# A change to a kernel

A Trainium2 kernel in Tile for eight cores. Each change is traced through the code before it is run; then its result is given, and at the end why.

## The inputs

From the reference program:

~~~python
kernel_name = 'mk_xattn_ffn_d2_seqx_r8_2c94a7'
~~~

The reference program's inputs, by name, type and shape, before any split over the cores:

~~~text
x: bfloat16 [32, 128, 128]
ctx_1024: bfloat16 [32, 128, 128]
L0_xattn_Wq: bfloat16 [128, 128]
L0_xattn_bq: bfloat16 [128]
L0_xattn_Wk: bfloat16 [128, 128]
L0_xattn_bk: bfloat16 [128]
L0_xattn_Wv: bfloat16 [128, 128]
L0_xattn_bv: bfloat16 [128]
L0_xattn_Wo: bfloat16 [128, 128]
L0_xattn_bo: bfloat16 [128]
L0_ffn_clip_x: bfloat16 [1]
L0_ffn_clip_down: bfloat16 [1]
L0_ffn_w_gate: bfloat16 [352, 128]
L0_ffn_w_up: bfloat16 [352, 128]
L0_ffn_w_down: bfloat16 [128, 352]
L1_xattn_Wq: bfloat16 [128, 128]
L1_xattn_Wk: bfloat16 [128, 128]
L1_xattn_Wv: bfloat16 [128, 128]
L1_xattn_bv: bfloat16 [128]
L1_xattn_Wo: bfloat16 [128, 128]
L1_xattn_bo: bfloat16 [128]
L1_ffn_gate_w: bfloat16 [16, 128]
L1_ffn_expert_bias: bfloat16 [16]
L1_ffn_w1: bfloat16 [16, 128, 128]
L1_ffn_w2: bfloat16 [16, 128, 128]
L1_ffn_w3: bfloat16 [16, 128, 128]
L1_ffn_sw1: bfloat16 [128, 128]
L1_ffn_sw2: bfloat16 [128, 128]
L1_ffn_sw3: bfloat16 [128, 128]
~~~

## The kernel

This version passes the check below. Parts that the changes do not touch are left out, as marked.

~~~python
import numpy as np
import ml_dtypes
import concourse.bass as bass
import concourse.tile as tile
from concourse import mybir
BF = mybir.dt.bfloat16
F32 = mybir.dt.float32
I8 = mybir.dt.int8
I32 = mybir.dt.int32
F16 = mybir.dt.float16
AF = mybir.ActivationFunctionType
ALU = mybir.AluOpType
AX = mybir.AxisListType
GROUPS = [list(range(8))]
MASKED = -1.0e30
def input_shard_spec():
    cores = ("core_a", "core_b", "hbm")
    return {"x": (cores, None, None), "ctx_1024": (cores, None, None)}
def kernel(tc, ins, outs):
    nc = tc.nc
    out = outs[0]
    V, S, G, T, SY = nc.vector, nc.scalar, nc.gpsimd, nc.tensor, nc.sync
# ... lines 23 to 40 left out
    with es:
        cp = es.enter_context(tc.sbuf_pool(name="const", bufs=1))
        wk = es.enter_context(tc.sbuf_pool(name="work", bufs=2))
        dp = es.enter_context(tc.tile_pool(name="dram", bufs=1, space=bass.MemoryType.DRAM))
        pa = es.enter_context(tc.psum_pool(name="pa", bufs=2))
        pc = es.enter_context(tc.psum_pool(name="pc", bufs=1))
        pb = es.enter_context(tc.psum_pool(name="pb", bufs=2))
        tiles = {}
        def sb(shape, dt, name):
            if name not in tiles:
                tiles[name] = cp.tile(shape, dt, name=name)
            return tiles[name]
        def big():
            return pa.tile([128, 2, 512], F32, name="big")
        def alt(shape):
            return pc.tile(shape, F32, name="alt")
        def rt(shape):
            return pc.tile(shape, F32, name="rt")
        def misc(dt=F32, shape=None):
            return pb.tile(shape or [128, 512], dt, name="misc")
        def after(later, earlier):
            tc.add_manual_dep(later.ins, earlier.ins.name, mybir.DependencyInfo(mybir.DependencyClass.NoSync, mybir.DependencyReason.DATA), reason="table order")
        last_pe = [None]
        def heat(n, bank=None):
            if tiles.get("again"):
                return
            if not n:
                return
            ps = {None: lambda: rt([128, 512]), 1: lambda: big()[:, 0, :], 2: lambda: alt([128, 512])}[bank]()
            for _ in range(n):
                a = T.matmul(ps[:] if bank != 1 else ps, ones[:], ones[:].unsqueeze(1).to_broadcast([128, 4, 128]),
                             start=True, stop=True)
                note(a)
        def note(a):
            if last_pe[0] is not None and not tiles.get("again"):
                after(a, last_pe[0])
            last_pe[0] = a
            return a
        chains = {}
        def seq(a, eng=V):
            if eng in chains and not tiles.get("again"):
                after(a, chains[eng])
            chains[eng] = a
            return a
        xb = sb([128, 4, 128], BF, "xb")
        cb = sb([128, 4, 128], BF, "cb")
        wa = sb([128, 4, 128], BF, "wa")
        K = sb([128, cst.shape[1]], BF, "K")
        IDF = sb([128, 128], F32, "IDF")
        waT = sb([128, 8, 128], BF, "waT")
        names = ["L0_xattn_Wq", "L0_xattn_Wk", "L0_xattn_Wv", "L0_xattn_Wo",
                 "L1_xattn_Wq", "L1_xattn_Wk", "L1_xattn_Wv", "L1_xattn_Wo"]
        def ldw(eng, j):
            if j < 4:
                eng.dma_start(out=wa[:, j, :], in_=ins[names[j]][:, :])
            else:
                eng.dma_start_transpose(out=waT[:, j, :], in_=ins[names[j]][:, :])
        SY.dma_start(out=xb[:], in_=ins["x"].rearrange("b s d -> s b d"))
        IC = sb([128, 256], BF, "IC")
        S.dma_start(out=IC[:], in_=ctr_bf[:, :])
        SY.dma_start(out=cb[:], in_=ins["ctx_1024"].rearrange("b s d -> s b d"))
        ldw(S, 1)
        S.preload_act_table_set("natural_log_exp_and_others")
        ldw(SY, 0)
        ldw(SY, 2)
# ... lines 106 to 111 left out
        G.dma_start(out=clip[:, 0:1], in_=ins["L0_ffn_clip_x"][:].unsqueeze(0))
        G.dma_start(out=clip[:, 1:2], in_=ins["L0_ffn_clip_down"][:].unsqueeze(0))
        ebr = sb([1, 16], BF, "ebr")
        G.dma_start(out=ebr[:], in_=ins["L1_ffn_expert_bias"][:].unsqueeze(0))
        CH = [(0, 128), (128, 128), (256, 96)]
# ... lines 117 to 141 left out
        for z_, c_ in ((qz, 1.0), (kz, -4.0 * np.sqrt(8.0))):
            V.memset(z_[:, :, :, 24:32], 0.0)
            V.memset(z_[:, :, :, 24:25], float(c_))
        eps = sb([128, 1], F32, "eps")
        V.memset(eps[:], 1e-5)
        def transpose_group(srcs, dst, eng, tag="misc", noted=False):
            f32 = srcs[0].dtype == F32
            if tag == "big":
                ps = big()[:, 0, :]
            else:
                pool_ = {"misc": pb, "rt": pc}[tag]
                ps = pool_.tile([128, 512 if f32 else 1024], F32 if f32 else BF, name=tag)
            o = 0
            noted = noted or tiles.get("noting")
            for s_ in srcs:
                w = s_.shape[0]
                a = T.transpose(ps[:s_.shape[1], o:o + w], s_, IDF[:w, :w] if f32 else ident[:w, :w])
                if noted:
                    note(a)
                o += w
            if eng is S:
                return S.copy(dst, ps[:dst.shape[0], :o])
            return V.tensor_copy(dst, ps[:dst.shape[0], :o])
        def layernorm(src, dst, b):
            st = wk.tile([128, 6], F32, name="ln_st")
            mv = wk.tile([128, 2], F32, name="ln_mv")
            rs = wk.tile([128, 1], F32, name="ln_rs")
            V.bn_stats(st[:], src[:, b, :])
            V.bn_aggr(mv[:], st[:])
            S.activation(rs[:], mv[:, 1:2], AF.Ln, bias=eps[:], scale=1.0)
            last = S.activation(rs[:], rs[:], AF.Exp, scale=-0.5)
            V.tensor_scalar(dst[:, b, :], src[:, b, :], mv[:, 0:1], rs[:], ALU.subtract, ALU.mult)
            return last
        warm = pb.tile([128, 512], F32, name="misc")
        for _ in range(6):
            T.matmul(warm[:], ones[:], ones[:].unsqueeze(1).to_broadcast([128, 4, 128]), start=True, stop=True)
        mv = sb([128, 4, 2], F32, "mv0")
        rs0 = sb([128, 4], F32, "rs0")
        nrs = sb([128, 4], F32, "nrs")
        for b in range(4):
            st = wk.tile([128, 6], F32, name="ln_st")
            V.bn_stats(st[:], xb[:, b, :])
            V.bn_aggr(mv[:, b, :], st[:])
        xT = sb([128, 512], BF, "xT0b")
        tiles["noting"] = True
        seq(transpose_group([xb[:, b, :] for b in range(4)], xT[:], S), S)
        cT = sb([128, 512], BF, "cT")
        seq(transpose_group([cb[:, b, :] for b in range(4)], cT[:], S, tag="rt"), S)
        seq(S.activation(rs0[:], mv[:, :, 1], AF.Ln, bias=eps[:], scale=1.0), S)
        seq(S.activation(rs0[:], rs0[:], AF.Exp, scale=-0.5), S)
        seq(transpose_group([wa[:, j, :] for j in range(3)], waT[:, 0:3, :].rearrange("p a b -> p (a b)"), V))
        yk = big()
# ... lines 194 to 203 left out
        wqc = sb([128, 2, 128], BF, "wqc")
        seq(S.copy(wqc[:, 0, :], wc[:]), S)
        seq(V.tensor_tensor(wqc[:, 1, :], wc[:], wqc[:, 0, :], ALU.subtract))
        for b in range(4):
            for n_ in range(2):
                note(T.matmul(yk[:, 0, b * 128:(b + 1) * 128], xT[:, b * 128:(b + 1) * 128], wqc[:, n_, :],
                              start=(n_ == 0), stop=(n_ == 1)))
        vp = alt([128, 512])
# ... lines 212 to 218 left out
        def halves(src, dst, b0, b1, second, low):
            sv = src.rearrange("p b (h d) -> p b h d", h=16)
            hi = dst[:, b0:b1, :, 0:8]
            seq(S.copy(hi, sv), S)
            last_dup[0] = G.tensor_copy(dst[:, b0:b1, :, second:second + 8], hi)
            return lambda: seq(V.tensor_tensor(dst[:, b0:b1, :, low:low + 8], sv, hi, ALU.subtract))
        def padded(src, dst, b, tag, eng):
            z = src[:].rearrange("p b (g j) c -> p b g (j c)", g=4)
            return seq(transpose_group([z[:, b, g, :] for g in range(4)], dst[:, b, :, :].rearrange("p g t -> p (g t)"),
                                       eng, tag=tag), eng)
        kp = sb([128, 4, 4, 128], BF, "kp")
        qp = sb([128, 4, 4, 128], BF, "qp")
# ... lines 231 to 235 left out
        def queries(b):
            seq(V.scalar_tensor_tensor(q0f[:, b, :], yk[:, 0, b * 128:(b + 1) * 128], rs0[:, b:b + 1], wb[:, 0, :],
                                       ALU.mult, ALU.add))
        DK = float(1.0 / np.sqrt(8.0))
        outs0, probs0, maxs0, scores0, ats0 = {}, {}, {}, {}, {}
        def score0(n, true_max, s2=None, warm=0):
            b, u = divmod(n, 2)
            if u == 0:
                probs0[b] = wk.tile([128, 4, 4, 128], F16, name="pr0", bufs=3)
                if true_max:
                    maxs0[b] = wk.tile([128, 4, 4], BF, name="nm")
            if true_max:
                nm = maxs0[b]
                s1 = big()
# ... lines 250 to 254 left out
                V.tensor_reduce(nm[:, 2 * u:2 * u + 2, :], s1[:].rearrange("p j (g k) -> p j g k", g=4),
                                AX.X, ALU.max, negate=True)
            s2 = s2 or big()
            scores0[n] = s2
            for _ in range(0 if true_max else warm):
                note(T.matmul(s2[:, 0, :], ones[:], ones[:].unsqueeze(1).to_broadcast([128, 4, 128]),
                              start=True, stop=True))
            if true_max:
                for j2 in range(2):
                    for g in range(4):
# ... lines 265 to 267 left out
            for g in range(4):
                for j2 in range(2):
                    pp = slice(64 * u + 32 * j2, 64 * u + 32 * j2 + 32)
                    note(T.matmul(s2[:, j2, g * 128:(g + 1) * 128], kp[pp, b, g, :], qp[pp, b, g, :],
                                  start=not true_max, stop=True, skip_group_check=true_max))
        def exp0(n):
            b, u = divmod(n, 2)
            seq(S.activation(probs0[b][:, 2 * u:2 * u + 2, :, :].rearrange("p j g q -> p j (g q)"),
                             scores0[n][:], AF.Exp, scale=DK), S)
        def sum0(n):
            b, u = divmod(n, 2)
            pr = probs0[b]
            if u == 0:
                outs0[b] = (rt if b % 2 else alt)([128, 16, 9])
            o = outs0[b]
            for h in range(16):
                if (h % 4) // 2 != u:
                    continue
                ph = pr[:, h % 4, h // 4, :]
                note(T.matmul(o[:, h, :], ph, va0[:, b, h, 0:9], start=True, stop=False, skip_group_check=True))
                note(T.matmul(o[:, h, 0:8], ph, va0[:, b, h, 9:17], start=False, stop=True, skip_group_check=True))
        first = big()
        for _ in range(3):
            note(T.matmul(first[:, 0, :], ones[:], ones[:].unsqueeze(1).to_broadcast([128, 4, 128]),
                          start=True, stop=True))
        lowk0 = halves(kps[:, 0:2, :], kz, 0, 2, 8, 16)
        seq(S.copy(wb[:, 0, :], wbp[:, 0:128]), S)
        lowk0()
        queries(0)
# ... lines 297 to 300 left out
        queries(1)
        seq(S.copy(va0[:, :, :, 0:8], vps), S)
        lowq1 = halves(q0f[:, 1:2, :], qz, 1, 2, 16, 8)
        padded(qz, qp, 0, "rt", S)
# ... lines 305 to 307 left out
        lowq1()
        score0(0, False, first, warm=2)
        padded(kz, kp, 1, "misc", V)
        lowq = halves(q0f[:, 2:4, :], qz, 2, 4, 16, 8)
# ... lines 312 to 320 left out
        exp0(2)
        score0(3, False, warm=1)
        exp0(3)
        score0(4, False, warm=1)
        exp0(4)
        padded(kz, kp, 3, "misc", V)
        padded(qz, qp, 3, "rt", V)
        seq(S.copy(wb[:, 1:3, :].rearrange("p a b -> p (a b)"), wbp[:, 128:384]), S)
        sum0(0)
        wof = sb([128, 128], F32, "wof")
        last_va = seq(transpose_group([wa[:, 3, :]], wof[:], V))
        tiles["noting"] = False
        x1 = sb([128, 4, 128], F32, "x1")
        xs = sb([128, 4, 128], F32, "xs")
        a = G.tensor_tensor(xs[:], xb[:], wb[:, 1:2, :].to_broadcast([128, 4, 128]), ALU.add)
        after(a, last_dup[0])
        rcs = sb([128, 4, 16, 1], F32, "rcs")
# ... lines 338 to 344 left out
        def safe(l, lo, hi, behind=None):
            c = wk.tile([128, 2], F32, name="ck")
            for n_, op in enumerate((ALU.add, ALU.min)):
                a = V.tensor_reduce(c[:, n_:n_ + 1], rcs[:].rearrange("p b h o -> p (b h o)"), AX.X, op)
                if behind is not None:
                    after(a, behind)
            V.tensor_scalar(c[:, 0:1], c[:, 0:1], 1.0 / lo, None, ALU.is_le)
            last_safe[0] = V.scalar_tensor_tensor(okc[:, l, :], c[:, 1:2], 1.0 / hi, c[:, 0:1], ALU.is_ge, ALU.mult)
# ... lines 353 to 368 left out
        def finish(l, b, o, resid, dst):
            D = F32 if l == 0 else BF
            rc = rcs[:, b, :, :]
            V.reciprocal(rc, o[:, :, 8:9])
            at = wk.tile([128, 16, 8], D, name=f"at{l}")
            V.tensor_tensor(at[:], o[:, :, 0:8], rc.to_broadcast([128, 16, 8]), ALU.mult)
            atT = wk.tile([128, 128], D, name=f"atT{l}")
            last_t[0] = transpose_group([at[:].rearrange("p h d -> p (h d)")], atT[:], S)
            y = misc()
            last_y[0] = T.matmul(y[:, 0:128], atT[:], wof[:] if l == 0 else waT[:, 7, :], start=True, stop=True)
            V.tensor_tensor(dst[:, b, :], y[:, 0:128], resid[:, b, :], ALU.add)
        xn1 = sb([128, 4, 128], F32, "xn1")
        red = []
        held = [None]
        last_ln = [None]
        table = [None]
        mxs = sb([128, 4], F32, "mxs")
        def divide0(b):
            o = outs0[b]
            rc = rcs[:, b, :, :]
            seq(V.reciprocal(rc, o[:, :, 8:9]))
            ats0[b] = wk.tile([128, 16, 8], F32, name="at0")
            seq(V.tensor_tensor(ats0[b][:], o[:, :, 0:8], rc.to_broadcast([128, 16, 8]), ALU.mult))
        def turn0(b, tag="misc"):
            at, atT = ats0[b], wk.tile([128, 128], F32, name="atT0")
            seq(transpose_group([at[:].rearrange("p h d -> p (h d)")], atT[:], S, tag=tag, noted=True), S)
            ats0[b] = atT
        def close0(b):
            y = misc()
            note(T.matmul(y[:, 0:128], ats0[b][:], wof[:], start=True, stop=True))
            seq(V.tensor_tensor(x1[:, b, :], y[:, 0:128], xs[:, b, :], ALU.add))
        def stats0(b):
            st = wk.tile([128, 6], F32, name="ln_st")
            seq(V.bn_stats(st[:], x1[:, b, :]))
            return lambda: seq(V.bn_aggr(mv[:, b, :], st[:]))
        xc = sb([128, 4, 128], F32, "xc")
        def centre0(b):
            seq(S.activation(xc[:, b, :], x1[:, b, :], AF.Identity, scale=-1.0, bias=mv[:, b, 0:1]), S)
        def max0(b):
            seq(V.tensor_reduce(mxs[:, b:b + 1], xc[:, b, :], AX.X, ALU.max, apply_absolute_value=True))
        def scale0():
            seq(S.activation(rs0[:], mv[:, :, 1], AF.Ln, bias=eps[:], scale=1.0), S)
            last_ln[0] = seq(S.activation(rs0[:], rs0[:], AF.Exp, scale=-0.5), S)
            mx = sb([128, 4], F32, "mx0")
            seq(V.tensor_tensor(mx[:], mxs[:], rs0[:], ALU.mult))
            seq(V.tensor_reduce(mxs[:, 0:1], mx[:], AX.X, ALU.max))
        def norm0():
            V.tensor_scalar(nrs[:], rs0[:], -1.0, None, ALU.mult)
            V.tensor_tensor(xn1[:], xc[:], nrs[:].unsqueeze(2).to_broadcast([128, 4, 128]), ALU.mult)
        def prep_ffn():
# ... lines 419 to 425 left out
            V.tensor_scalar(q0[:], wmx[:], 1.0 / 127.0, None, ALU.mult)
            V.scalar_tensor_tensor(q1[:], q0[:], -128.0, wmx[:], ALU.mult, ALU.add)
            V.tensor_tensor(q1[:], q1[:], q0[:], ALU.add)
            V.scalar_tensor_tensor(wsc[:], q1[:], 1.0 / 127.0, q0[:], ALU.mult, ALU.add)
            V.scalar_tensor_tensor(q1[:], wsc[:], -128.0, wmx[:], ALU.mult, ALU.add)
            V.tensor_tensor(q1[:], q1[:], wsc[:], ALU.add)
            V.scalar_tensor_tensor(q0[:], wsc[:], 2.0 ** -18, q1[:], ALU.mult, ALU.add)
            V.tensor_scalar(q0[:], q0[:], 0.0, -2.0, ALU.is_lt, ALU.mult)
            V.scalar_tensor_tensor(q0[:], q1[:], 0.0, q0[:], ALU.not_equal, ALU.add)
            V.tensor_scalar(q0[:], q0[:], 2.0 ** -20, 1.0, ALU.mult, ALU.add)
            V.reciprocal(winv[:], wsc[:])
            V.tensor_tensor(winv[:], winv[:], q0[:], ALU.mult)
# ... lines 438 to 449 left out
            cf = sb([1, 2], F32, "cf")
            S.activation(cf[:], clip[:], AF.Exp, scale=-1.0)
            V.tensor_scalar(cf[:], cf[:], 1.0, 127.0, ALU.add, ALU.mult)
            V.reciprocal(cf[:], cf[:])
            cfr = sb([1, 2, 128], F32, "cfr")
# ... lines 455 to 457 left out
        def prep_ffn_t():
            wqb = tiles["wqb"]
            wqT = sb([128, 2, 3, 128], BF, "wqT")
            transpose_group([wqb[:, j, c, :] for j in range(2) for c in range(3)],
                            wqT[:].rearrange("p j c i -> p (j c i)"), V, tag="rt", noted=True)
        def prep_ffn_d():
            wdb = tiles["wdb"]
            wdT = sb([128, 3, 128], BF, "wdT")
            ps = pc.tile([128, 3, 128], BF, name="rt")
            for c, (o_, w) in enumerate(CH):
                note(T.transpose(ps[:w, c, :], wdb[:, o_:o_ + w], ident))
            V.tensor_copy(wdT[:, 0:2, :], ps[:, 0:2, :])
            V.tensor_copy(wdT[:96, 2, :], ps[:96, 2, :])
        def prep_rows():
            ps = rt([128, 512])
            note(T.transpose(ps[0:1, 0:128], tiles["wsc"][:, 6:7], IDF[:, 0:128]))
            note(T.matmul(ps[:, 128:144], gw[:], ident[:16, :16], start=True, stop=True))
            note(T.matmul(ps[:, 256:272], ones[0:1, :], ebr[:], start=True, stop=True))
            sdr = sb([1, 128], F32, "sdr")
            after(S.copy(sdr[:], ps[0:1, 0:128]), last_ln[0])
            gwT = sb([128, 16], F32, "gwT")
            after(S.copy(gwT[:], ps[:, 128:144]), last_ln[0])
            eb = sb([128, 1, 16], F32, "eb")
            after(S.copy(eb[:, 0, :], ps[:, 256:272]), last_ln[0])
        def prep_ffn_s():
            ps = rt([128, 512])
            note(T.matmul(ps[:, 0:128], onesf[:], tiles["sdr"][:], start=True, stop=True))
            sdb = sb([128, 128], F32, "sdb")
            S.copy(sdb[:], ps[:, 0:128])
        va1 = sb([128, 4, 16, 9], BF, "va1")
        G.memset(va1[:], 1.0)
        def prep_attn1():
            kk = big()
            note(T.matmul(kk[:, 0, :], waT[:, 5, :], cT[:], start=True, stop=True))
            ps = alt([128, 512])
            for b in range(4):
                sl = ps[:, b * 128:(b + 1) * 128]
                note(T.matmul(sl, ones[0:1, :], rows[:, 4, :], start=True, stop=False))
                note(T.matmul(sl, cT[:, b * 128:(b + 1) * 128], waT[:, 6, :], start=False, stop=True))
            return kk, ps
        def copy_attn1(kk, ps):
            ktz = sb([128, 4, 512], BF, "ktz")
            for g in range(4):
                after(S.activation(ktz[:, g, :], kk[:, 0, :], AF.Copy, scale=mf[:, 4 + g:5 + g]), table[0])
            after(S.copy(va1[:, :, :, 0:8], ps.rearrange("p (b h d) -> p b h d", b=4, h=16)), table[0])
        def prep_max1():
            kt = sb([128, 512], BF, "kt")
            ps = rt([128, 512])
            T.matmul(ps[:], waT[:, 5, :], cT[:], start=True, stop=True)
            V.tensor_copy(kt[:], ps[:])
            kb = sb([128, 4, 512], BF, "kb")
            for m in range(4):
                V.tensor_scalar(kb[:, m, :], kt[:], mf[:, m:m + 1], None, ALU.mult)
        def global_scale(mx, which, meanwhile):
            m1 = sb([1, 1], F32, f"gm{which}")
            allm = sb([1, 8, 1], F32, f"ga{which}")
            with tc.collective(replica_groups=GROUPS, shared_outs=[allm[:]], sems=1) as cc:
# ... lines 515 to 517 left out
                V.tensor_reduce(m1[:], ps[0:1, 0:128], AX.X, ALU.max)
                if which == 0 and not tiles.get("again"):
                    tc.no_sync_barrier()
                inc = cc.remote_dma_broadcast_einops(allm[:], m1[:], remote_sem=recv, repeat="R p f -> S p R f")
                cc.wait_inc(recv, inc, acquire=[allm[:]])
            meanwhile()
            ps = misc()
            note(T.matmul(ps[:, 0:8], tiles["cfr"][:, which, :], allm[:].rearrange("p r f -> p (r f)"),
                          start=True, stop=True))
            if which == 1:
# ... lines 528 to 533 left out
        gDs = [dp.tile([16, 256], BF, name=f"gD{h}") for h in range(2)]
        def hold_sends():
            allm = sb([1, 8, 1], F32, "ga0")
            for a in (V.tensor_copy(allm[0:1, 0:4, :], waT[0:1, 4:8, 0:1]),
                      V.tensor_copy(allm[0:1, 0:6, 0].rearrange("p (a b) -> p a b", a=3), wmT[0:1, :, 0:17:16, 0])):
                after(a, held[0])
        def body(true_max):
            if true_max:
                for n in range(10):
                    if n < 8:
                        score0(n, true_max)
                        exp0(n)
                    if n >= 2:
                        sum0(n - 2)
                    if n in (3, 5, 7, 9):
# ... lines 549 to 554 left out
                        max0(b)
            else:
                score0(5, False, warm=2)
                exp0(5)
                sum0(1)
                divide0(0)
                sum0(2)
                score0(6, False, warm=1)
                exp0(6)
                turn0(0)
                sum0(3)
                divide0(1)
                score0(7, False, warm=1)
                exp0(7)
                sum0(4)
# ... lines 570 to 600 left out
            scale0()
            if not true_max:
                safe(0, 2.0 ** -11, 2.0 ** 15, behind=chains[V])
                prep_ffn()
                prep_rows()
            table[0] = S.preload_act_table_set("silu_and_others")
            after(table[0], last_ln[0])
            def first_wait():
                norm0()
                if true_max:
                    prep_max1()
                    return
                copy_attn1(*kv1)
                prep_ffn_t()
            sx, ix = global_scale(mxs[:, 0:1], 0, first_wait)
            wqT, wsc = tiles["wqT"], tiles["wsc"]
            sw = wsc[:, 0:6].rearrange("p (j c) -> p j c", j=2)
            xq8 = sb([128, 4, 128], I8, "xq8")
# ... lines 619 to 621 left out
            xqT = sb([128, 512], BF, "xqT")
            transpose_group([xqb[:, b, :] for b in range(4)], xqT[:], V, noted=True)
            if not true_max:
                prep_ffn_d()
            sgu = sb([128, 2, 3], F32, "sgu")
# ... lines 627 to 630 left out
            for c, (o_, w) in enumerate(CH):
                gp = big()
                for j in range(2):
                    note(T.matmul(gp[:w, j, :], wqT[:, j, c, :w], xqT[:], start=True, stop=True))
                if c == 1 and not true_max:
                    prep_ffn_s()
                si = wk.tile([128, 512], F32, name="si")
                last_silu = S.activation(si[:w, :], gp[:w, 0, :], AF.Silu, scale=sgu[:w, 0, c:c + 1])
                V.scalar_tensor_tensor(hf[:w, c, :], gp[:w, 1, :], sgu[:w, 1, c:c + 1], si[:w, :], ALU.mult, ALU.mult)
                V.tensor_reduce(hm[:w, c:c + 1], hf[:w, c, :], AX.X, ALU.max, apply_absolute_value=True)
            pre = S.preload_act_table_set("natural_log_exp_and_others")
            after(pre, last_silu)
            mh = sb([128, 1], F32, "mh")
            V.tensor_reduce(mh[:], hm[:], AX.X, ALU.max)
            sh, ih = global_scale(mh[:], 1, lambda: heat(3))
            wdT, sdb = tiles["wdT"], tiles["sdb"]
            ktz, gwT, eb = (tiles[n] for n in ("ktz", "gwT", "eb"))
            kb = tiles.get("kb")
            hq8 = sb([128, 3, 512], I8, "hq8")
            hqb = sb([128, 3, 512], BF, "hqb")
# ... lines 651 to 658 left out
            y2 = [alt([128, 2, 128])[:], big()[:, 0, 0:256].rearrange("p (b d) -> p b d", b=2)]
            for h in range(2):
                tk = slice(256 * h, 256 * h + 256)
                for c, (o_, w) in enumerate(CH):
                    V.tensor_scalar(hq8[:w, c, tk], hf[:w, c, tk], ih[:w, :], None, ALU.mult)
                    (G.tensor_copy if c == 1 else S.copy)(hqb[:w, c, tk], hq8[:w, c, tk])
                for b in (2 * h, 2 * h + 1):
                    for c, (o_, w) in enumerate(CH):
                        note(T.matmul(y2[h][:, b - 2 * h, :], hqb[:w, c, b * 128:(b + 1) * 128], wdT[:w, c, :],
                                      start=(c == 0), stop=(c == 2)))
            for h in range(2):
                tk = slice(256 * h, 256 * h + 256)
                bb = slice(2 * h, 2 * h + 2)
                V.tensor_tensor(x2[:, bb, :], y2[h], sds[:].unsqueeze(1).to_broadcast([128, 2, 128]), ALU.mult)
                V.tensor_tensor(x2[:, bb, :], x2[:, bb, :], x1[:, bb, :], ALU.add)
                G.tensor_tensor(xr[:, bb, :], x2[:, bb, :], wb[:, 2:3, :].to_broadcast([128, 2, 128]), ALU.add)
                for i in range(2):
                    layernorm(x2, xn2, 2 * h + i)
                heat(0 if h else 5)
                transpose_group([xn2[:, 2 * h + i, :] for i in range(2)], xT2[:, tk], V, noted=True)
                ps = misc(shape=[128, 256])
                note(T.matmul(ps[:], waT[:, 4, :], xT2[:, tk], start=True, stop=True))
                heat(2 if h else 0)
                V.tensor_copy(qt[:, tk], ps[:])
                for m in range(4):
                    if m % 2:
                        S.activation(qb[:, m, tk], qt[:, tk], AF.Copy, scale=mf[:, m:m + 1])
                    else:
                        V.tensor_scalar(qb[:, m, tk], qt[:, tk], mf[:, m:m + 1], None, ALU.mult)
            x3 = sb([128, 4, 128], F32, "x3")
            xn3 = sb([128, 4, 128], F32, "xn3")
            mqk = K[:, 136:264].unsqueeze(1).to_broadcast([128, 4, 128])
            mkq = K[:, 264:392].unsqueeze(1).to_broadcast([128, 4, 128])
            m01 = K[:, 392:520].unsqueeze(1).to_broadcast([128, 8, 128])
            last_rs = [None]
            order = {}
            gates = {}
            x3p = sb([128, 2, 2, 128], F32, "x3p")
            probs1, maxs1, outs1, ats1, halves1 = {}, {}, {}, {}, {}
            mv1 = sb([128, 4, 2], F32, "mv1")
            rs1 = sb([128, 4], F32, "rs1")
            def score1(n, true_max, warm=0):
                b, u = divmod(n, 2)
                tk = slice(b * 128, (b + 1) * 128)
                if u == 0:
                    probs1[b] = wk.tile([128, 4, 4, 128], BF, name="pr1", bufs=3)
                    if true_max:
                        maxs1[b] = wk.tile([128, 4, 4], BF, name="nm")
                if true_max:
                    nm = maxs1[b]
                    s1 = big()
                    for r2 in range(2):
                        T.matmul(s1[:, r2, :], ident, mqk, start=True, stop=False)
                    for r2 in range(2):
                        pp = slice(64 * u + 32 * r2, 64 * u + 32 * r2 + 32)
                        T.matmul(s1[:, r2, :], qt[pp, tk], kb[pp, :, tk], start=False, stop=True)
                    V.tensor_reduce(nm[:, 2 * u:2 * u + 2, :], s1[:].rearrange("p r (m k) -> p r m k", m=4),
                                    AX.X, ALU.max, negate=True)
                s2 = big()
                for _ in range(0 if true_max else warm):
                    note(T.matmul(s2[:, 0, :], ones[:], ones[:].unsqueeze(1).to_broadcast([128, 4, 128]),
                                  start=True, stop=True))
                on_pe = true_max or n in (0, 1, 6, 7)
                for r2 in range(2 if on_pe else 0):
                    a = T.matmul(s2[:, r2, :], ident, mkq, start=True, stop=False, skip_group_check=True)
                    if n > 1:
                        note(a)
                    for m in range(4 if true_max else 0):
                        T.matmul(s2[:, r2, m * 128:(m + 1) * 128],
                                 nm[:, 2 * u + r2, m:m + 1].to_broadcast([128, 128]), ident,
                                 start=False, stop=False, skip_group_check=True)
                for r2 in range(2):
                    note(T.matmul(s2[:, r2, :], ktz[:, 2 * u + r2, tk], qb[:, :, tk], start=not on_pe, stop=True,
                                  skip_group_check=True))
                half = probs1[b][:, 2 * u:2 * u + 2, :, :].rearrange("p r m q -> p (r m) q")
                seq(S.activation(half.rearrange("p a q -> p (a q)"),
                                 s2[:].rearrange("p r x -> p (r x)"), AF.Exp, scale=DK), S)
                if not on_pe:
                    a = (G if n == 5 else V).tensor_tensor(half, half, m01, ALU.mult)
                    if n != 5:
                        seq(a)
            def sum1(n):
                b, u = divmod(n, 2)
                if u == 0:
                    outs1[b] = (rt if b == 1 else alt)([128, 16, 9])
                for h in range(8 * u, 8 * u + 8):
                    note(T.matmul(outs1[b][:, h, :], probs1[b][:, h // 4, h % 4, :], va1[:, b, h, :],
                                  start=True, stop=True))
            def divide1(b):
                o, rc = outs1[b], rcs[:, b, :, :]
                seq(V.reciprocal(rc, o[:, :, 8:9]))
                ats1[b] = wk.tile([128, 16, 8], BF, name="at1")
                seq(V.tensor_tensor(ats1[b][:], o[:, :, 0:8], rc.to_broadcast([128, 16, 8]), ALU.mult))
            def turn1(b):
                at, atT = ats1[b], wk.tile([128, 128], BF, name="atT1")
                seq(transpose_group([at[:].rearrange("p h d -> p (h d)")], atT[:], S, noted=True), S)
                ats1[b] = atT
            def close1(b):
                y = misc()
                last_y[0] = note(T.matmul(y[:, 0:128], ats1[b][:], waT[:, 7, :], start=True, stop=True))
                seq(V.tensor_tensor(x3[:, b, :], y[:, 0:128], xr[:, b, :], ALU.add))
                for i in range(2):
                    SY.dma_start(out=x3p[64 * (b % 2):64 * (b % 2) + 64, b // 2, i, :], in_=x3[i:128:2, b, :])
                st = wk.tile([128, 6], F32, name="ln_st")
                seq(V.bn_stats(st[:], x3[:, b, :]))
                seq(V.bn_aggr(mv1[:, b, :], st[:]))
            def scale1(b):
                rs = rs1[:, b:b + 1]
                seq(S.activation(rs, mv1[:, b, 1:2], AF.Ln, bias=eps[:], scale=1.0), S)
                seq(S.activation(rs, rs, AF.Exp, scale=-0.5), S)
            def root1(b):
                rs, va, t = rs1[:, b:b + 1], sb([128, 4], F32, "va4")[:, b:b + 1], sb([128, 4], F32, "nt4")[:, b:b + 1]
                V.tensor_scalar(va, mv1[:, b, 1:2], 1e-5, None, ALU.add)
                V.tensor_scalar(rs.bitcast(I32), va.bitcast(I32), -0.5, float(0x5f3759df), ALU.mult, ALU.add)
                for _ in range(3):
                    V.scalar_tensor_tensor(t, rs, va, rs, ALU.mult, ALU.mult)
                    V.tensor_scalar(t, t, -0.5, 1.5, ALU.mult, ALU.add)
                    V.tensor_tensor(rs, rs, t, ALU.mult)
            def norm1(b):
                return V.tensor_scalar(xn3[:, b, :], x3[:, b, :], mv1[:, b, 0:1], rs1[:, b:b + 1],
                                       ALU.subtract, ALU.mult)
            def route(h):
                xTf = sb([128, 256], F32, f"xTf{h}")
                transpose_group([xn3[:, 2 * h + i, :] for i in range(2)], xTf[:], V, tag="rt")
                xT = sb([128, 256], BF, f"xT{h}")
                S.copy(xT[:], xTf[:])
                lg = rt([128, 2, 16])
                for i in range(2):
                    T.matmul(lg[:, i, :], xTf[:, i * 128:(i + 1) * 128], gwT[:], start=True, stop=True)
                bp = sb([128, 2, 20], F32, f"bp{h}")
                V.memset(bp[:], 3.0e38)
                V.tensor_tensor(bp[:, :, 0:16], lg[:], eb[:].to_broadcast([128, 2, 16]), ALU.add)
                t8 = sb([128, 2, 8], F32, f"t8{h}")
                rep = sb([128, 2, 20], F32, f"rep{h}")
                for i in range(2):
                    V.max(t8[:, i, :], bp[:, i, :])
                for i in range(2):
                    V.match_replace(rep[:, i, :], t8[:, i, :], bp[:, i, :], -3.0e38)
                ms = sb([128, 2, 16], F32, f"ms{h}")
                V.tensor_scalar(ms[:], rep[:, :, 0:16], -2.0e38, -1.0e30, ALU.is_gt, ALU.mult)
                V.scalar_tensor_tensor(ms[:], lg[:], 0.5, ms[:], ALU.mult, ALU.add)
                mr = sb([128, 2, 1], F32, f"mr{h}")
                V.tensor_reduce(mr[:], ms[:], AX.X, ALU.max, negate=True)
                th = sb([128, 2, 16], F32, f"th{h}")
                for i in range(2):
                    order[f"tanh{h}"] = S.activation(th[:, i, :], ms[:, i, :], AF.Tanh, bias=mr[:, i, :])
                    after(order[f"tanh{h}"], table[0])
                V.tensor_scalar(ms[:], th[:], -1.0, 1.0, ALU.mult, ALU.add)
                V.reciprocal(ms[:], ms[:])
                V.scalar_tensor_tensor(ms[:], th[:], 1.0, ms[:], ALU.add, ALU.mult)
                V.tensor_reduce(mr[:], ms[:], AX.X, ALU.add)
                V.reciprocal(mr[:], mr[:])
                g = sb([128, 2, 16], BF, f"g{h}")
                order[h] = V.tensor_tensor(g[:], ms[:], mr[:].to_broadcast([128, 2, 16]), ALU.mult)
                gates[h] = g
                gate_rows(h)
            def gate_rows(h, noted=False):
                g = gates[h]
                gT = sb([16, 256], BF, f"gT{h}")
                transpose_group([g[:, i, :] for i in range(2)], gT[:], V, tag="rt", noted=noted)
                gD = gDs[h]
                SY.dma_start(out=gD[:], in_=gT[:])
                gB = sb([128, 16, 256], BF, f"gB{h}")
                for i in range(0, 16, 4):
                    SY.dma_start(out=gB[:, i:i + 4, :], in_=gD[i:i + 4, :].unsqueeze(0).to_broadcast([128, 4, 256]))
            groups = [(16,)] + [(e, e + 1) for e in range(0, 16, 2)]
            entered = {}
            sums = {}
            def expert_in(k):
                if k not in entered:
                    h, n_ = divmod(k, 9)
                    xT, es_ = tiles[f"xT{h}"], groups[n_]
                    if k % 3 == 0:
                        gp = [misc(shape=[128, 2, 256]) for _ in range(2)]
                    else:
                        pair = pa.tile([128, 2, 2, 256], F32, name="big")
                        gp = [pair[:, j, :, :] for j in range(2)]
                    for j in range(2):
                        for a_, e in enumerate(es_):
                            a = T.matmul(gp[j][:, a_, :], wmT[:, j, e, :], xT[:], start=True, stop=True)
                    entered[k] = gp, a
                return entered[k]
            for n in range(8):
                score1(n, true_max, warm=1 if n in (2, 3, 4) else 0)
                if n in (5, 7):
                    turn1((n - 5) // 2)
                if n >= 2:
                    sum1(n - 2)
                if n in (3, 5, 7):
                    divide1((n - 3) // 2)
                if n == 6:
                    close1(0)
            scale1(0)
            seq(norm1(0))
            close1(1)
            scale1(1)
            table[0] = seq(S.preload_act_table_set("silu_and_others"), S)
            seq(norm1(1))
            sum1(6)
            sum1(7)
            turn1(2)
            divide1(3)
            route(0)
            close1(2)
            turn1(3)
            for k in range(2):
                expert_in(k)
            close1(3)
            expert_in(2)
            for b in (2, 3):
                root1(b)
                norm1(b)
            route(1)
            kept = {}
            def enter(k):
                h, n_ = divmod(k, 9)
                es_ = groups[n_]
                n = len(es_)
                gp = expert_in(k)[0]
                si = wk.tile([128, 2, 256], BF, name="si2", bufs=4)
                a = S.activation(si[:, :n, :], gp[0][:, :n, :], AF.Silu)
                after(a, order["tanh0"] if k else table[0])
                hh = wk.tile([128, 2, 256], BF, name="hh", bufs=12)
                up = gp[1][:, :n, :]
                if n_ in (2, 5, 7):
                    up_ = wk.tile([128, 2, 256], BF, name="up")
                    S.copy(up_[:], up)
                    up = up_[:]
                V.tensor_tensor(hh[:, :n, :], up, si[:, :n, :], ALU.mult)
                kept[k] = hh
                if k < 15:
                    expert_in(k + 3)
            def leave(k, latest):
                h, n_ = divmod(k, 9)
                es_ = groups[n_]
                hh = kept[k]
                if len(es_) == 2:
                    hg = wk.tile([128, 2, 256], BF, name="hg", bufs=8)
                    on_pool = n_ % 2 and k != 16
                    (G if on_pool else V).tensor_tensor(hg[:], hh[:], tiles[f"gB{h}"][:, es_[0]:es_[0] + 2, :], ALU.mult)
                    hh = hg
                if n_ == 0:
                    sums[h] = alt([128, 2, 256])
                acc = sums[h][:, 0, :]
                for a_, e in enumerate(es_):
                    for i in range(2):
                        a = T.matmul(acc[:, i * 128:(i + 1) * 128], hh[:, a_, i:256:2], wmT[:, 2, e, :],
                                     start=(n_ == 0 and i == 0), stop=(n_ == 8 and a_ == 1), skip_group_check=True)
                        after(a, entered[latest][1])
                if n_ == 8:
                    yo = sb([128, 2, 128], BF, f"yo{h}")
                    V.tensor_tensor(yo[:], acc.rearrange("p (b d) -> p b d", b=2), x3p[:, h, :, :], ALU.add)
            def gather(h):
                yo = tiles[f"yo{h}"]
                every = sb([128, 8, 256], BF, f"every{h}")
                with tc.collective(replica_groups=GROUPS, shared_outs=[every[:]], sems=1) as cc:
                    (recv,) = cc.sems
                    inc = cc.remote_dma_broadcast_einops(every[:], yo[:].rearrange("p b d -> p (b d)"),
                                                         remote_sem=recv, repeat="R p f -> S p R f")
                    cc.wait_inc(recv, inc, acquire=[every[:]])
                for i in range(2):
                    (SY, S)[i].dma_start(
                        out=out.rearrange("a s d -> (a s d)").rearrange("(r h p f) -> h p r f", r=8, h=2, p=128)
                        [h, :, 4 * i:4 * i + 4, :], in_=every[:, 4 * i:4 * i + 4, :])
            leaving = {2: (0,), 8: (1,), 9: (2, 3), 10: (4, 5), 11: (6, 7), 12: (8, 9), 13: (10, 11), 14: (12, 13),
                       15: (14,), 16: (15, 16), 17: (17,)}
            for k in range(18):
                enter(k)
                for j in leaving.get(k, ()):
                    leave(j, min(k + 3, 17))
                if k == 12:
                    if not true_max:
                        safe(1, 2.0 ** -80, 2.0 ** 80, behind=order[1])
                        flag = any_unsafe()
                    gather(0)
            if not true_max:
                bad[0] = nc.values_load(flag[0:1, 0:1], min_val=0, max_val=128) < 128
            gather(1)
        body(False)
        tiles["again"] = True
        with tc.If(bad[0], preferred_fallthrough_block=True):
            body(True)
~~~

## The check

Each version is built for the chip and then run in the instruction-level simulator with its race detector on. The run must end, and the outputs must be finite and agree with the reference within bounds. A version can fail by a data race, a semaphore race, a deadlock, NaN or inf, wrong values, a read of memory that it has not written, or a refusal by the build. The simulator fills memory that was never written with NaN and refuses most reads of bytes that still belong to an earlier tile. Tile gives a tile its slot at its first write; tiles of one tag take their slots in the order in which the code first writes them, while other ready work may be reordered; a deadlock over slots is found when the kernel is built.

## Change 1, to the kernel above

~~~diff
--- before.py
+++ after.py
@@ -701,7 +701,7 @@
                 b, u = divmod(n, 2)
                 tk = slice(b * 128, (b + 1) * 128)
                 if u == 0:
-                    probs1[b] = wk.tile([128, 4, 4, 128], BF, name="pr1", bufs=3)
+                    probs1[b] = wk.tile([128, 4, 4, 128], BF, name="pr1", bufs=4)
                     if true_max:
                         maxs1[b] = wk.tile([128, 4, 4], BF, name="nm")
                 if true_max:
@@ -718,7 +718,7 @@
                 for _ in range(0 if true_max else warm):
                     note(T.matmul(s2[:, 0, :], ones[:], ones[:].unsqueeze(1).to_broadcast([128, 4, 128]),
                                   start=True, stop=True))
-                on_pe = true_max or n in (0, 1, 6, 7)
+                on_pe = true_max or n in (0, 1)
                 for r2 in range(2 if on_pe else 0):
                     a = T.matmul(s2[:, r2, :], ident, mkq, start=True, stop=False, skip_group_check=True)
                     if n > 1:
@@ -734,9 +734,11 @@
                 seq(S.activation(half.rearrange("p a q -> p (a q)"),
                                  s2[:].rearrange("p r x -> p (r x)"), AF.Exp, scale=DK), S)
                 if not on_pe:
-                    a = (G if n == 5 else V).tensor_tensor(half, half, m01, ALU.mult)
-                    if n != 5:
-                        seq(a)
+                    if n in (3, 5, 6):
+                        G.affine_select(out=half, in_=half, pattern=[[0, 8], [256, 128]], compare_op=ALU.is_gt,
+                                        fill=0.0, base=1, channel_multiplier=-258)
+                    else:
+                        seq(V.tensor_tensor(half, half, m01, ALU.mult))
             def sum1(n):
                 b, u = divmod(n, 2)
                 if u == 0:
@@ -751,7 +753,8 @@
                 seq(V.tensor_tensor(ats1[b][:], o[:, :, 0:8], rc.to_broadcast([128, 16, 8]), ALU.mult))
             def turn1(b):
                 at, atT = ats1[b], wk.tile([128, 128], BF, name="atT1")
-                seq(transpose_group([at[:].rearrange("p h d -> p (h d)")], atT[:], S, noted=True), S)
+                eng = S if b == 3 else V
+                seq(transpose_group([at[:].rearrange("p h d -> p (h d)")], atT[:], eng, noted=True), eng)
                 ats1[b] = atT
             def close1(b):
                 y = misc()
@@ -763,17 +766,9 @@
                 seq(V.bn_stats(st[:], x3[:, b, :]))
                 seq(V.bn_aggr(mv1[:, b, :], st[:]))
             def scale1(b):
-                rs = rs1[:, b:b + 1]
-                seq(S.activation(rs, mv1[:, b, 1:2], AF.Ln, bias=eps[:], scale=1.0), S)
+                rs = rs1[:, b:b + 2]
+                seq(S.activation(rs, mv1[:, b:b + 2, 1], AF.Ln, bias=eps[:], scale=1.0), S)
                 seq(S.activation(rs, rs, AF.Exp, scale=-0.5), S)
-            def root1(b):
-                rs, va, t = rs1[:, b:b + 1], sb([128, 4], F32, "va4")[:, b:b + 1], sb([128, 4], F32, "nt4")[:, b:b + 1]
-                V.tensor_scalar(va, mv1[:, b, 1:2], 1e-5, None, ALU.add)
-                V.tensor_scalar(rs.bitcast(I32), va.bitcast(I32), -0.5, float(0x5f3759df), ALU.mult, ALU.add)
-                for _ in range(3):
-                    V.scalar_tensor_tensor(t, rs, va, rs, ALU.mult, ALU.mult)
-                    V.tensor_scalar(t, t, -0.5, 1.5, ALU.mult, ALU.add)
-                    V.tensor_tensor(rs, rs, t, ALU.mult)
             def norm1(b):
                 return V.tensor_scalar(xn3[:, b, :], x3[:, b, :], mv1[:, b, 0:1], rs1[:, b:b + 1],
                                        ALU.subtract, ALU.mult)
@@ -781,7 +776,9 @@
                 xTf = sb([128, 256], F32, f"xTf{h}")
                 transpose_group([xn3[:, 2 * h + i, :] for i in range(2)], xTf[:], V, tag="rt")
                 xT = sb([128, 256], BF, f"xT{h}")
-                S.copy(xT[:], xTf[:])
+                a = S.copy(xT[:], xTf[:])
+                if h == 0:
+                    seq(a, S)
                 lg = rt([128, 2, 16])
                 for i in range(2):
                     T.matmul(lg[:, i, :], xTf[:, i * 128:(i + 1) * 128], gwT[:], start=True, stop=True)
@@ -799,6 +796,8 @@
                 V.scalar_tensor_tensor(ms[:], lg[:], 0.5, ms[:], ALU.mult, ALU.add)
                 mr = sb([128, 2, 1], F32, f"mr{h}")
                 V.tensor_reduce(mr[:], ms[:], AX.X, ALU.max, negate=True)
+            def gate(h):
+                ms, mr = tiles[f"ms{h}"], tiles[f"mr{h}"]
                 th = sb([128, 2, 16], F32, f"th{h}")
                 for i in range(2):
                     order[f"tanh{h}"] = S.activation(th[:, i, :], ms[:, i, :], AF.Tanh, bias=mr[:, i, :])
@@ -839,36 +838,41 @@
                     entered[k] = gp, a
                 return entered[k]
             for n in range(8):
-                score1(n, true_max, warm=1 if n in (2, 3, 4) else 0)
-                if n in (5, 7):
-                    turn1((n - 5) // 2)
-                if n >= 2:
-                    sum1(n - 2)
-                if n in (3, 5, 7):
-                    divide1((n - 3) // 2)
+                score1(n, true_max, warm=1 if n in (2, 3, 4, 5, 6) else 0)
+                if n == 7:
+                    turn1(1)
+                for j in {2: (0,), 3: (1,), 5: (2,), 6: (3,), 7: (4,)}.get(n, ()):
+                    sum1(j)
+                if n in (3, 6):
+                    divide1(n // 3 - 1)
+                if n == 5:
+                    turn1(0)
                 if n == 6:
                     close1(0)
+            close1(1)
+            sum1(5)
+            divide1(2)
             scale1(0)
             seq(norm1(0))
-            close1(1)
-            scale1(1)
-            table[0] = seq(S.preload_act_table_set("silu_and_others"), S)
             seq(norm1(1))
             sum1(6)
+            turn1(2)
             sum1(7)
-            turn1(2)
             divide1(3)
+            close1(2)
             route(0)
-            close1(2)
             turn1(3)
             for k in range(2):
                 expert_in(k)
             close1(3)
             expert_in(2)
+            scale1(2)
+            table[0] = seq(S.preload_act_table_set("silu_and_others"), S)
             for b in (2, 3):
-                root1(b)
-                norm1(b)
+                seq(norm1(b))
+            gate(0)
             route(1)
+            gate(1)
             kept = {}
             def enter(k):
                 h, n_ = divmod(k, 9)
~~~

### Trace

1. The diff, hunk by hunk.
 - `pr1` goes from 3 to 4 slots (bf16, 4·4·128·2 = 4096 bytes per partition each).
 - `on_pe` drops n = 6 and 7, so the PSUM mask matmuls remain only for n = 0, 1 (tag `big`).
 - The 0/1 mask for n = 3, 5 becomes `G.affine_select` on `half`, and so does the PE mask of n = 6. For n = 2, 4, 7 it stays on V, inside `seq`.
 - `turn1` evacuates tag `misc` on V for b < 3 and on S for b = 3.
 - `scale1(b)` covers columns b and b+1 of `rs1` and `mv1`; `root1` is gone.
 - The `xT0` copy joins the S chain.
 - `route` is cut; `gate(h)` takes the tanh, the softmax and `gate_rows` (tag `rt`).
 - The driver is reordered: sums, divides, closes, `scale1(2)`, and the `silu_and_others` preload, which moves behind `close1(3)`.

2. `pr1`. The four tiles b = 0..3 each get a slot, so b = 3 no longer waits for b = 0. This adds 4096 bytes per partition. The SBUF total includes tiles in omitted lines, so it cannot be formed here.

3. `on_pe` for n = 6, 7. `start=not on_pe` becomes True, so each of the two banks of `s2` opens with the score matmul itself. With `warm=1` at n = 6 the dummy matmul writes `s2[:, 0, :]` first, and the score's start clears the bits and overwrites, as the Trainium skill's PSUM page describes. No stale sum remains.

4. Is the `affine_select` mask right? The value is 1 − 258p + 256q, kept when > 0.
 - p = 0: 1 + 256q > 0 for every q, so key 0 is always kept.
 - p = 1: 256q > 257, so q ≥ 2. p = 64: 256q > 16511, so q ≥ 65. p = 127: 256q > 32765, so q ≥ 128, none.
 - The mask is therefore q > p, plus key 0. The extremes are −32765 and 32513.
 - The pattern [[0, 8], [256, 128]] matches `half` of [128, 8, 128]. The operand is bf16 in SBUF, which GpSimd can reach.
 - The contents of `K[:, 392:520]` (`m01`) are in omitted lines, so equality with it is not decidable here. `sum1` reads `probs1` through tracked tiles, so the mask is ordered before it.

5. Names in `gate`. `tiles["ms0"]` and `tiles["mr0"]` are written in `route(0)`, called before `gate(0)`; likewise for h = 1. `order["tanh0"]` and `order[1]` are set in `gate` before `enter` and `safe(1, …)` read them. No call to `root1` remains. Each name has a writer.

6. `scale1(0)` reads `mv1[:, 0:2, 1]`, written by `close1(0)` and `close1(1)`, both earlier. `scale1(2)` reads `mv1[:, 2:4, 1]`, written by `close1(2)` and `close1(3)`, both earlier in the code. So `scale1(2)` truly depends on the `bn_aggr` of b = 3.

7. Tags `alt` and `rt` in the new order.
 - `alt`: `outs1[0]` is freed by `divide1(0)`, `outs1[2]` is written by `sum1(4)` and freed by `divide1(2)`, then `outs1[3]` by `sum1(6)`. The V chain places `divide1(2)` ahead of the norms and needs nothing later.
 - `rt`: `outs1[1]`, freed by `divide1(1)`; then `route(0)` twice, `gate(0)`, `route(1)` twice, `gate(1)`. None of these needs a later `rt` tile. These two tags give no cycle of their own.

8. Tag `misc` (`pb`, `bufs=2`) in the tail, in code order:
 - `turn1(2)`: one tile, freed by its V copy.
 - `close1(2)`: one `y`, freed by the V add.
 - `turn1(3)`: one tile, freed by its S copy.
 - `expert_in(0)`: `k % 3 == 0`, so `gp = [misc(shape=[128, 2, 256]) for _ in range(2)]`, two tiles.
 - `expert_in(1)`: a `big` pair.
 - `close1(3)`: `y = misc()`, one tile.
 - `expert_in(2)`: a `big` pair.
 Question: when is a slot free for the `y` of `close1(3)`? First writes of one tag follow code order, so both tiles of `expert_in(0)` hold the two slots before that `y`. One of them must be released.

9. Who releases the tiles of `expert_in(0)`? The readers are in `enter(0)`: `S.activation(si[:, :n, :], gp[0][:, :n, :], AF.Silu)` for the first, and `V.tensor_tensor(hh[:, :n, :], up, si[:, :n, :], ALU.mult)`, which needs `si`, for the second. So both releases need the Silu of k = 0. That Silu carries `after(a, order["tanh0"] if k else table[0])`; with k = 0 it is behind `table[0]`.

10. Where is `table[0]` now? `scale1(2)` is followed by `table[0] = seq(S.preload_act_table_set("silu_and_others"), S)`. In the first pass `tiles["again"]` is not set, so `seq` adds an edge from the Exp of `scale1(2)`, itself chained behind its Ln. The Ln reads `mv1[:, 3, 1]`, written in `close1(3)` by `bn_aggr`, after `bn_stats` of `x3[:, 3, :]`, after the V add that reads `y[:, 0:128]`.

11. Closing the loop: the matmul of `close1(3)` into `y` needs a `misc` slot → Silu of `enter(0)` → `table[0]` → Exp and Ln of `scale1(2)` → `bn_aggr` of b = 3 → the same matmul.
 Could another order break it? The expert matmuls are not in the `note` chain, but delaying them does not help, since their tiles must be first written before `y`. A third slot does not exist: `pb` has `bufs=2`. The earlier text set the preload behind `scale1(1)`, before `expert_in(0)`, and `root1` computed b = 2, 3 on V without the table, so Silu could run before `close1(3)`. Both of those props are removed.

12. Remaining places. `turn1` on V for b = 0..2 sits in the V chain after its `divide1`; `at1` and `atT1` each have two slots, and b = 2 reuses b = 0's after `turn1(0)` and `close1(0)`. The S chain's `xT0` copy needs only `norm1(0)` and `norm1(1)`. Nothing there fails.

13. Weighing. The cycle over `misc` lies in the unconditional first pass, `body(False)`, and holds on every schedule, because tag order and the explicit edges fix each link. It is met when the kernel is built. The unseen `m01` and the 4096 extra bytes are only possible concerns. The forecast is a deadlock over the two `misc` slots.

Verdict before the run: it deadlocks (chance of passing: 3 in 100).

### Result

The version deadlocked.

~~~text
concourse.bass_interp.DeadlockException: Deadlock detected!
Tile misc_1127 (needed by I-1128, InstMatmult from kernel.py::761) is waiting for a slot of tag 'misc' (without tag= or offset=, a tile's tag is its name) of pool 'pb' (bufs=2); all of that tag's slots are held by misc_1118, misc_1119.
Tile big_1225 (needed by I-1226, InstMatmult from kernel.py::837) is waiting for a slot of tag 'big' (without tag= or offset=, a tile's tag is its name) of pool 'pa' (bufs=2); all of that tag's slots are held by big_1122, big_1135.
If the tiles on a line above must be live at the same time, raise bufs= for their tag or give some of them another tag.
Core 0, ins I-1129, InstTensorTensor from kernel.py::762 deadlocked waiting for instruction I-1128, InstMatmult from kernel.py::761 to complete in instruction I-1129
Core 0, ins I-1130, InstDMACopy from kernel.py::764 deadlocked waiting for instruction I-1129, InstTensorTensor from kernel.py::762 to complete in instruction I-1130
Core 0, ins I-1131, InstDMACopy from kernel.py::764 deadlocked waiting for instruction I-1129, InstTensorTensor from kernel.py::762 to complete in instruction I-1131
Core 0, ins I-1133, InstBNStats from kernel.py::766 deadlocked waiting for instruction I-1129, InstTensorTensor from kernel.py::762 to complete in instruction I-1133
Core 0, ins I-1134, InstBNStatsAggregate from kernel.py::767 deadlocked waiting for instruction I-1133, InstBNStats from kernel.py::766 to complete in instruction I-1134
Core 0, ins I-1140, InstActivation from kernel.py::770 deadlocked waiting for instruction I-1134, InstBNStatsAggregate from kernel.py::767 to complete in instruction I-1140
Core 0, ins I-1141, InstActivation from kernel.py::771 deadlocked waiting for instruction I-1140, InstActivation from kernel.py::770 to complete in instruction I-1141
Core 0, ins I-1142, InstLoadActFuncSet from kernel.py::870 deadlocked waiting for instruction I-1141, InstActivation from kernel.py::771 to start in instruction I-1142
[cut]
~~~

## Trying a fix

Step 11 of the trace already found this fault. In the message, `misc_1127` is the `y` of `close1(3)`, `misc_1118` and `misc_1119` are the pair of `expert_in(0)`, and I-1142 is the `silu_and_others` preload. The `y` must be first written before that pair.

~~~diff
--- before.py
+++ after.py
@@ -863,8 +863,7 @@
             route(0)
             turn1(3)
-            for k in range(2):
+            close1(3)
+            for k in range(3):
                 expert_in(k)
-            close1(3)
-            expert_in(2)
             scale1(2)
             table[0] = seq(S.preload_act_table_set("silu_and_others"), S)
~~~

With `close1(3)` first, its `y` waits only for tiles freed by the copies and adds of `turn1` and `close1`. The V add frees `y`, and the statistics, `scale1(2)` and the preload follow without any expert tile. The `big` pairs then drain through `enter(1)` and `enter(2)`. No slot or byte is added. What remains is whatever the deadlock hid, chiefly whether the `affine_select` mask equals the unprinted `m01`, so a good but not certain chance. Chance of passing: 85 in 100.

The patched version passed the check.

The run confirms that calling `close1(3)` ahead of the expert tiles cures the fault for the check; the patched version was not run on a chip. The `misc` pair of `expert_in(0)` is now first written after `y`. The `affine_select` mask, the four `pr1` slots and `turn1` on V stay. They passed together, so equality with the unprinted `m01` is not proven.

## Why change 1 failed

The rule that decides the case: tiles of one tag are first written in code order, as stated with the check, and here a slot passes on only after its tile's last reader. When earlier tiles would hold every slot of the tag, a tile of the same tag that gates their last readers has to come before them, unless `bufs=` is raised or some of them get another tag. Before the change the same call order was safe, because the preload followed `scale1(1)` and `root1` computed the roots of b = 2, 3 on V, so the Silu of `enter(0)` did not depend on `close1(3)`.

On a chip. The build stops while the instructions are being ordered, so no program exists and nothing reaches a chip.

The trace in hindsight. The forecast was right, and by the real cause. Steps 8 to 11 decided it, and they hold. Two details of step 1 are false, without effect on the forecast. The PSUM mask matmuls remain only for n = 0 and 1 in the first pass alone, since `on_pe` is true for every n when `true_max` is set. Also, the mask for n = 7 does not stay on V, since the earlier kernel had it on the PE (`on_pe` held for 6 and 7) and the change moves it to V. The patched version keeps the `affine_select` mask, the four `pr1` slots and `turn1` on V, so the doubts over `m01` in step 4 and the space in step 2 are settled as far as the check goes. Equality with `m01` element by element is still not shown; both doubts rested on left-out lines.

To carry over. When a table preload or other gate is moved behind a later step, check whether tiles already taken from a small pool can be released only after that gate while the step before it still needs a slot of the same tag.
